# A change to a kernel

A Trainium2 kernel in Tile. Each change is traced through the code before it is run; then its result is given, and at the end why.

## The inputs

From the reference program:

~~~python
kernel_name = 'mk_prb_d2_jaxref_r8_9703f1'
~~~

The reference program's inputs, by name, type and shape:

~~~text
L0_attn_x: float32 [4, 256, 512]
L0_attn_Wq_d: float32 [512, 12]
L0_attn_bq_d: float32 [12]
L0_attn_W_qk: float32 [12, 128]
L0_attn_b_qk: float32 [128]
L0_attn_Wkv_d: float32 [512, 4]
L0_attn_bkv_d: float32 [4]
L0_attn_Wv_u: float32 [4, 512]
L0_attn_bv_u: float32 [512]
L0_attn_Wo: float32 [512, 512]
L0_attn_bo: float32 [512]
L0_ffn_W_gate: float16 [1792, 512]
L0_ffn_W_up: float16 [1792, 512]
L0_ffn_W_down: float16 [512, 1792]
L1_attn_in_proj_w: float32 [512, 2048]
L1_attn_conv_w: float32 [1024, 4]
L1_attn_conv_b: float32 [1024]
L1_attn_x_proj_w: float32 [64, 1024]
L1_attn_dt_proj_w: float32 [1024, 32]
L1_attn_dt_bias: float32 [1024]
L1_attn_A_log: float32 [1024, 16]
L1_attn_D_param: float32 [1024]
L1_attn_out_proj_w: float32 [512, 1024]
L1_attn_dt_ln_w: float32 [32]
L1_attn_B_ln_w: float32 [16]
L1_attn_C_ln_w: float32 [16]
L1_ffn_base_W: float32 [512, 512]
L1_ffn_router_W: float32 [8, 512]
L1_ffn_lora_A: float32 [8, 512, 16]
L1_ffn_lora_B: float32 [8, 16, 512]
~~~

## The kernel

This version passes the check below. Parts that the changes do not touch are left out, as marked.

~~~python
from contextlib import ExitStack
import concourse.bass as bass
import concourse.tile as tile
from concourse import mybir
from concourse._compat import with_exitstack
F16 = mybir.dt.float16
F32 = mybir.dt.float32
F32R = mybir.dt.float32r
AF = mybir.ActivationFunctionType
ALU = mybir.AluOpType
AX = mybir.AxisListType
PSUM = bass.MemoryType.PSUM
DRAM = bass.MemoryType.DRAM
P = 128
B, S, D = 4, 256, 512
T = B * S
NTB = T // P
HC = D // P
NH, KVL, QL = 32, 4, 12
M = 1792
MC = M // P
DIN, NST, KC, RK = 1024, 16, 4, 32
DC = DIN // P
NE, LR = 8, 16
NG = 4
LN_EPS = 1e-5
RMS_EPS = 1e-6
C_ID, C_REP, C_MK, C_MQ, C_REV, C_BLK, C_END = 0, 128, 256, 260, 264, 280, 344
V_CW, V_CB, V_DB, V_AL, V_D, V_END = 0, 4, 5, 6, 22, 23
@with_exitstack
def block_kernel(
    ctx: ExitStack,
# ... lines 33 to 43 left out
    inx_d: bass.AP,
    inz_d: bass.AP,
    vec_d: bass.AP,
    xp_d: bass.AP,
    dtw_d: bass.AP,
    lnw_d: bass.AP,
    ow_d: bass.AP,
    base_d: bass.AP,
    rl_d: bass.AP,
    lb_d: bass.AP,
    out_d: bass.AP,
):
    nc = tc.nc
    mm = nc.tensor.matmul
    keep = ctx.enter_context(tc.tile_pool(name="keep", bufs=1))
    x = keep.tile([P, NTB, D], F32, name="x")
    for tb in range(NTB):
        (nc.sync if tb % 2 == 0 else nc.scalar).dma_start(
            x[:, tb, :], x_d[tb * P : (tb + 1) * P, :]
        )
    cst = keep.tile([P, C_END], F32, name="cst")
    nc.sync.dma_start(cst, cst_d)
    ident = cst[:, C_ID : C_ID + P]
    rep = cst[:, C_REP : C_REP + P]
    eps = keep.tile([P, 2], F32, name="eps")
    nc.vector.memset(eps[:, 0:1], LN_EPS)
    nc.vector.memset(eps[:, 1:2], RMS_EPS)
    def layernorm_T(tbs, pool, psum, dst, bufs, split=None):
        n = len(tbs)
        mv = pool.tile([P, n, 2], F32, tag="ln_mv", name="mv", bufs=2)
        for i, tb in enumerate(tbs):
            st = pool.tile([P, 6], F32, tag="ln_st", name="st", bufs=2)
            nc.vector.bn_stats(st, x[:, tb, :])
            nc.vector.bn_aggr(mv[:, i, :], st)
        rs = pool.tile([P, n], F32, tag="ln_rs", name="rs", bufs=2)
        nc.scalar.activation(rs, mv[:, :, 1], AF.Sqrt, bias=eps[:, 0:1])
        nc.vector.reciprocal(rs, rs)
        for i, tb in enumerate(tbs):
            xn = pool.tile([P, D], F32, tag="ln_xn", name="xn", bufs=bufs)
            nc.vector.tensor_scalar(
                xn, x[:, tb, :], mv[:, i, 0:1], rs[:, i : i + 1], ALU.subtract, ALU.mult
            )
            pt = psum.tile([P, HC, P], F32, tag="mm", name="pt")
            for hc in range(HC):
                nc.tensor.transpose(pt[:, hc, :], xn[:, hc * P : (hc + 1) * P], ident)
            out = dst[:, :, i * P : (i + 1) * P]
            if i % 2 == 0:
                nc.vector.tensor_copy(out, pt)
            else:
                nc.scalar.copy(out, pt)
            if split is not None:
                hi, lo = (t[:, :, i * P : (i + 1) * P] for t in split)
# ... lines 96 to 103 stand in the diff
    ap1 = att.enter_context(tc.tile_pool(name="att", bufs=1, side="right"))
    wlat = ap1.tile([P, HC, QL + P], F32, name="wlat")
    nc.sync.dma_start(wlat, wlat_d)
    wqk = ap1.tile([QL, 1 + 2 * P], F32, name="wqk")
    nc.sync.dma_start(wqk, wqk_d)
    blat = ap1.tile([P, 3], F32, name="blat")
    nc.sync.dma_start(blat, blat_d)
    mat = l0.enter_context(tc.tile_pool(name="mat", bufs=1))
    m_att = mat.tile([P, 2, D], F32, name="m_att")
    with tc.tile_pool(name="fold", bufs=1) as fold:
        wvt = fold.tile([P, 4, P], F32, name="wvt")
        nc.scalar.dma_start(wvt, wvt_d)
        wo = fold.tile([P, 4, D], F32, name="wo")
        nc.scalar.dma_start(wo, wo_d)
        bo = fold.tile([1, D + P], F32, name="bo")
        nc.sync.dma_start(bo, bo_d)
        for hf in range(2):
            pm = psmm.tile([P, D], F32, tag="mm", name="pm")
            for c in range(2):
                mm(pm, lhsT=wvt[:, 2 * hf + c, :], rhs=wo[:, 2 * hf + c, :],
                   start=(c == 0), stop=(c == 1 and hf == 1))
# ... lines 125 to 132 stand in the diff
    nc.gpsimd.memset(zk, 0.0)
    mpl2 = []
    for i in range(2):
        t = ap1.tile([P, 2, 2, 4, 4, 8], F32, name=f"mpl{i}")
        nc.gpsimd.memset(t, 0.0)
        mpl2.append(t)
    def latents(th):
        tok = slice(th * 512, (th + 1) * 512)
        xnT = ap1.tile([P, HC, 512], F32, tag="xnT", name="xnT")
        xs = tuple(
            ffn.tile([P, HC, 512], F32R, tag=f"x{n}", name=f"x{n}") for n in ("hi", "lo")
        )
        layernorm_T(range(4 * th, 4 * th + 4), ap1, psmm, xnT, 2, xs)
        pc = psmm.tile([P, 512], F32, tag="mm", name="pc")
        for hc in range(HC):
            mm(pc[:QL, :], lhsT=wlat[:, hc, 0:QL], rhs=xnT[:, hc, :],
               start=(hc == 0), stop=(hc == HC - 1))
        cq = ap1.tile([QL, 512], F32, tag="cq", name="cq", bufs=2)
        nc.scalar.activation(cq, pc[:QL, :], AF.Identity, bias=wqk[:, 0:1])
        pk = psmm.tile([P, 512], F32, tag="mm", name="pk")
        for hc in range(HC):
            mm(pk, lhsT=wlat[:, hc, QL:], rhs=xnT[:, hc, :],
               start=(hc == 0), stop=(hc == HC - 1))
        nc.scalar.activation(kT[:, tok], pk, AF.Identity, bias=blat[:, 2:3])
        for hf in range(2):
            pq = psmm.tile([P, 512], F32, tag="mm", name="pq")
            mm(pq, lhsT=wqk[:, 1 + hf * P : 1 + (hf + 1) * P], rhs=cq, start=True, stop=True)
            nc.vector.tensor_scalar(
                q8[:, hf, tok], pq, blat[:, hf : hf + 1], 1.0 / KVL**0.5, ALU.add, ALU.mult
            )
        pz = psmm.tile([P, 4, 8], F32, tag="mm", name="pz")
        for i in range(4):
            nc.tensor.transpose(
                pz[:, i, :], kT[0:8, th * 512 + i * P : th * 512 + (i + 1) * P], ident[0:8, 0:8]
            )
        nc.vector.tensor_copy(zk[:, 4 * th : 4 * th + 4, 24:32], pz)
        return xs
    def scores_max(b):
        kbd = ap1.tile([P, 4, S], F32, tag="kbd", name="kbd")
        for h4 in range(4):
            nc.vector.tensor_scalar_mul(
                kbd[:, h4, :], kT[:, b * S : (b + 1) * S], cst[:, C_MK + h4 : C_MK + h4 + 1]
            )
        mpl = mpl2[b % 2]
        for qb in range(2):
            q0 = b * S + qb * P
            for hf in range(2):
                for gp in range(2):
                    for hp in range(2):
                        sc = pssc.tile([P, 2, 512], F32, tag="sc", name="sc")
                        for j in range(2):
                            r0 = 32 * (2 * gp + j)
                            mm(sc[:, j, :], lhsT=q8[r0 : r0 + 32, hf, q0 : q0 + P],
                               rhs=kbd[r0 : r0 + 32, 2 * hp : 2 * hp + 2, :],
                               start=True, stop=True)
                        nc.vector.tensor_reduce(
                            mpl[:, qb, hf, 2 * gp : 2 * gp + 2, 2 * hp : 2 * hp + 2, 4],
                            sc.rearrange("p j (h k) -> p j h k", h=2), AX.X, ALU.max,
                        )
        return mpl
    def attend(b, mpl):
        pm = psmm.tile([P, 2, S], F32, tag="mm", name="pmT")
        for hf in range(2):
            for qb in range(2):
                nc.tensor.transpose(
                    pm[:, hf, qb * P : (qb + 1) * P],
                    mpl[:, qb, hf].rearrange("p g h r -> p (g h r)"), ident,
                )
        qm = ap1.tile([P, 2, S], F32, tag="qm", name="qm", bufs=1)
        nc.vector.tensor_tensor(qm, pm, q8[:, :, b * S : (b + 1) * S], ALU.add)
        qbd = []
        for hf in range(2):
            t = ap1.tile([P, 4, S], F32, tag="qbd", name="qbd", bufs=2)
            for h4 in range(4):
                nc.vector.tensor_scalar_mul(
                    t[:, h4, :], qm[:, hf, :], cst[:, C_MQ + h4 : C_MQ + h4 + 1]
                )
            qbd.append(t)
        av = psav.tile([P, 2, S], F32, tag="av", name="av")
        def weighted(hf, gp, c, hp, pe):
            for j in range(2):
                r0 = 32 * (2 * gp + j)
                for i in range(2):
                    h4 = 2 * hp + i
                    mm(av[r0 : r0 + 32, hf, :],
                       lhsT=zk[:, 2 * b + c, 24 - 8 * h4 : 56 - 8 * h4],
                       rhs=pe[:, j, i * S : (i + 1) * S],
                       start=(c == 0 and h4 == 0), stop=(c == 1 and h4 == 3))
        last = None
        for hf in range(2):
            for gp in range(2):
                for c in range(2):
                    for hp in range(2):
                        sc = pssc.tile([P, 2, 512], F32, tag="sc", name="scT")
                        k0 = b * S + c * P
                        for j in range(2):
                            r0 = 32 * (2 * gp + j)
                            mm(sc[:, j, :], lhsT=kT[r0 : r0 + 32, k0 : k0 + P],
                               rhs=qbd[hf][r0 : r0 + 32, 2 * hp : 2 * hp + 2, :],
                               start=True, stop=True)
                        pe = ap1.tile([P, 2, 512], F32, tag="pe", name="pe", bufs=2)
                        nc.scalar.activation(pe, sc, AF.Exp)
                        if last is not None:
                            weighted(*last)
                        last = (hf, gp, c, hp, pe)
        weighted(*last)
        return av
    def normalize(b, av, o8n):
        o8 = ap1.tile([P, 2, S], F32, tag="o8", name="o8")
        nc.scalar.copy(o8, av)
        pd = psmm.tile([P, 2, S], F32, tag="mm", name="pden")
        mm(pd.rearrange("p a b -> p (a b)"), lhsT=rep, rhs=o8.rearrange("p a b -> p (a b)"),
           start=True, stop=True)
        rd = ap1.tile([P, 2, S], F32, tag="rd", name="rd")
        nc.vector.reciprocal(rd, pd)
        nc.vector.tensor_tensor(o8n[:, :, (b % 2) * S : (b % 2 + 1) * S], o8, rd, ALU.mult)
    def gate_up(th, m, xs, hs):
        wgu = []
        for k in range(2):
            t = ffn.tile([P, HC, P], F32R, tag="wgu", name="wgu", bufs=5)
            nc.gpsimd.dma_start(t, wgu_d[m, :, k])
            wgu.append(t)
        if th == 0 and m % 2 == 1:
            nc.gpsimd.dma_start(wd[:, m - 1 : m + 1, :], wd_d[:, m - 1 : m + 1, :])
        def product(k, name):
            ps = psmm.tile([P, 512], F32, tag="mm", name=name)
            for hc in range(HC):
                for j in range(2):
                    mm(ps, lhsT=wgu[k][:, hc, :], rhs=xs[j][:, hc, :],
                       start=(hc == 0 and j == 0), stop=(hc == HC - 1 and j == 1))
            return ps
        pg = product(0, "pg")
        g = ffn.tile([P, 512], F32, tag="g", name="g", bufs=2)
        nc.scalar.activation(g, pg, AF.Silu)
        pu = product(1, "pu")
# ... lines 268 to 275 stand in the diff
                mm(po, lhsT=o8n[:, hf, i * P : (i + 1) * P], rhs=m_att[:, hf, :],
                   start=(hf == 0), stop=False)
            for m in range(MC):
                for j in range(2):
                    mm(po, lhsT=hs[j][:, m, i * P : (i + 1) * P], rhs=wd[:, m, :],
                       start=False, stop=(m == MC - 1 and j == 1))
# ... lines 282 to 290 stand in the diff
            mpl = scores_max(b)
            for _ in range(2):
                gate_up(th, m, xs, hs)
                m += 1
            av = attend(b, mpl)
            for _ in range(3):
                gate_up(th, m, xs, hs)
                m += 1
            normalize(b, av, o8n)
            for _ in range(2):
# ... lines 301 to 489 stand in the diff
        nc.vector.reciprocal(m2, m2)
        nc.vector.scalar_tensor_tensor(sel, sel, 2.0, over(m2), ALU.mult, ALU.mult)
# ... lines 492 to 554 stand in the diff
        return np.zeros(shape, np.float32)
    def chunked(w, n=P):
        return w.reshape(-1, n, w.shape[1]).transpose(1, 0, 2)
    row = np.arange(P)
    hh, r, h4 = row // 8, row % 8, (row // 8) % 4
    cst = f32((P, C_END))
    cst[:, C_ID : C_ID + P] = np.eye(P)
    cst[:, C_REP : C_REP + P] = (r[:, None] == 4) & (hh[:, None] == hh[None, :])
    mask = h4[:, None] == np.arange(4)[None, :]
    cst[:, C_MK : C_MK + 4] = mask
    cst[:, C_MQ : C_MQ + 4] = np.where(r[:, None] == 4, -1.0, 1.0) * mask
    cst[:, C_REV : C_REV + 2 * NE] = np.tile(np.arange(NE, 0, -1), 2)[None, :]
    for a, z in ((0, RK), (RK, RK + NST), (RK + NST, RK + 2 * NST)):
        cst[a:z, C_BLK + a : C_BLK + z] = 1.0 / (z - a)
    wlat = f32((D, QL + P))
    wlat[:, :QL] = i["L0_attn_Wq_d"]
    wqk = f32((QL, 1 + 2 * P))
    wqk[:, 0] = i["L0_attn_bq_d"]
    blat = f32((P, 3))
    w4 = i["L0_attn_W_qk"].reshape(QL, 2, 16, KVL)
    b4 = i["L0_attn_b_qk"].reshape(2, 16, KVL)
    for k in range(KVL):
        wlat[:, QL + k :: 8] = i["L0_attn_Wkv_d"][:, k : k + 1]
        wqk[:, 1 + k :: 8] = w4[:, :, :, k].reshape(QL, 32)
        blat[k::8, 0:2] = b4[:, :, k].T
        blat[k::8, 2] = i["L0_attn_bkv_d"][k]
    blat[4::8, 2] = 1.0
    blat[5::8, 2] = 1.0
    wvt = f32((NH, 16, 16, 8))
    wv = i["L0_attn_Wv_u"].reshape(KVL, NH, 16)
    for h in range(NH):
        wvt[h, :, h % 16, :KVL] = wv[:, h, :].T
        wvt[h, :, h % 16, KVL] = i["L0_attn_bv_u"][h * 16 : (h + 1) * 16]
    bo = f32((1, D + P))
    bo[0, :D] = i["L0_attn_bo"]
    bo[0, D + 5] = 1.0
    wgu = np.stack([i["L0_ffn_W_gate"], i["L0_ffn_W_up"]])
    wgu = wgu.reshape(2, MC, P, HC, P).transpose(1, 4, 0, 3, 2)
    w_in = i["L1_attn_in_proj_w"].reshape(HC, P, 2, DC, P).transpose(2, 1, 3, 0, 4)
    vec = np.concatenate(
        [i["L1_attn_conv_w"], i["L1_attn_conv_b"][:, None], i["L1_attn_dt_bias"][:, None],
         i["L1_attn_A_log"], i["L1_attn_D_param"][:, None]], axis=1,
    )
    lora_a = i["L1_ffn_lora_A"].transpose(1, 0, 2).reshape(D, NE * LR)
    return {
        "x": i["L0_attn_x"].reshape(T, D),
        "cst": cst,
        "wlat": chunked(wlat),
        "wqk": wqk,
        "blat": blat,
        "wvt": wvt.reshape(4, P, P).transpose(1, 0, 2),
# ... lines 606 to 608 left out
        "wd": chunked(i["L0_ffn_W_down"].T),
        "inx": w_in[0],
        "inz": w_in[1],
        "vec": chunked(vec),
        "xp": chunked(i["L1_attn_x_proj_w"].T),
        "dtw": i["L1_attn_dt_proj_w"].T,
        "lnw": np.concatenate(
            [i["L1_attn_dt_ln_w"], i["L1_attn_B_ln_w"], i["L1_attn_C_ln_w"]]
        )[:, None],
        "ow": chunked(i["L1_attn_out_proj_w"].T),
        "base": chunked(i["L1_ffn_base_W"].T),
        "rl": chunked(np.concatenate([i["L1_ffn_router_W"].T, lora_a], axis=1)),
        "lb": i["L1_ffn_lora_B"].reshape(NE * LR, D),
    }
def kernel(**inputs):
# ... lines 624 to 629 left out
    for name, a in laid.items():
        a = np.ascontiguousarray(a)
        arrays[f"in_{name}"] = a
        args.append(
            nc.dram_tensor(f"in_{name}", a.shape, mybir.dt.from_np(a.dtype), kind="ExternalInput").ap()
        )
    args.append(nc.dram_tensor("out_0", (T, D), F32, kind="ExternalOutput").ap())
# ... lines 637 to 639 left out
    return r.results[0]["out_0"].reshape(B, S, D)
~~~

## The check

Each version is built for the chip and then run in the instruction-level simulator with its race detector on. The run must end, and the outputs must be finite and agree with the reference within bounds. A version can fail by a data race, a semaphore race, a deadlock, NaN or inf, wrong values, a read of memory that it has not written, or a refusal by the build. The simulator fills memory that was never written with NaN and refuses most reads of bytes that still belong to an earlier tile. Tile gives a tile its slot at its first write; tiles of one tag take their slots in the order in which the code first writes them, while other ready work may be reordered; a deadlock over slots is found when the kernel is built. The race detector takes semaphore waits and drains, with what follows from them, as order. Queue order serves between TensorE's matmuls and transposes, except in the row-tile case below; on another engine it does not order a compute instruction's write after an earlier compute instruction's read, whatever the distance. It also counts as data races, when nothing orders them, two engines on one PSUM bank and 32-partition quadrant, reads included; two matmuls from different row tiles of one tiling mode into one bank and quadrant; and two Pool instructions in which different Q7 cores both read or both write the same 16 partitions, the cores being counted from each operand's start partition. A wait on an engine's compute instruction covers its earlier compute instructions. Most reads of SBUF or PSUM bytes last written under another tensor's name are refused, padding included.

## Change 1, to the kernel above

~~~diff
--- before.py
+++ after.py
@@ -96,8 +96,8 @@
                 nc.scalar.copy(hi, pt)
                 nc.vector.tensor_tensor(lo, pt, hi.bitcast(F32), ALU.subtract)
     l0 = ctx.enter_context(ExitStack())
+    psmm = ctx.enter_context(tc.tile_pool(name="psmm", bufs=3, space=PSUM))
     ps0 = ExitStack()
-    psmm = ps0.enter_context(tc.tile_pool(name="psmm", bufs=3, space=PSUM))
     pssc = ps0.enter_context(tc.tile_pool(name="pssc", bufs=2, space=PSUM))
     psav = ps0.enter_context(tc.tile_pool(name="psav", bufs=1, space=PSUM))
     att = ExitStack()
@@ -125,8 +125,9 @@
             if hf == 0:
                 mm(pm, lhsT=bo[:, D : D + P], rhs=bo[:, 0:D], start=False, stop=True)
             nc.vector.tensor_copy(m_att[:, hf, :], pm)
-    ffn = l0.enter_context(tc.tile_pool(name="ffn", bufs=1))
-    wd = ffn.tile([P, MC, D], F32R, name="wd")
+    hid = l0.enter_context(tc.tile_pool(name="hid", bufs=1))
+    wd = hid.tile([P, MC, D], F32R, name="wd")
+    ffn = att.enter_context(tc.tile_pool(name="ffn", bufs=1))
     kT = ap1.tile([P, T], F32, name="kT")
     q8 = ap1.tile([P, 2, T], F32, name="q8")
     zk = ap1.tile([P, NTB, 56], F32, name="zk")
@@ -268,8 +269,8 @@
         nc.vector.tensor_tensor(g, g, pu, ALU.mult)
         nc.gpsimd.tensor_copy(hs[0][:, m, :], g)
         nc.vector.tensor_tensor(hs[1][:, m, :], g, hs[0][:, m, :].bitcast(F32), ALU.subtract)
-    def down(th, hs, o8n):
-        for i in range(4):
+    def down(th, hs, o8n, blocks):
+        for i in blocks:
             tb = 4 * th + i
             po = psmm.tile([P, D], F32, tag="mm", name="po")
             for hf in range(2):
@@ -282,9 +283,9 @@
             nc.vector.tensor_tensor(x[:, tb, :], x[:, tb, :], po, ALU.add)
     for th in range(2):
         xs = latents(th)
-        o8n = ffn.tile([P, 2, 512], F32, tag="o8n", name="o8n")
+        o8n = hid.tile([P, 2, 512], F32, tag="o8n", name="o8n")
         hs = tuple(
-            ffn.tile([P, MC, 512], F32R, tag=f"h{n}", name=f"h{n}") for n in ("hi", "lo")
+            hid.tile([P, MC, 512], F32R, tag=f"h{n}", name=f"h{n}") for n in ("hi", "lo")
         )
         m = 0
         for b in (2 * th, 2 * th + 1):
@@ -301,189 +302,258 @@
                 gate_up(th, m, xs, hs)
                 m += 1
         if th == 0:
-            down(th, hs, o8n)
+            down(th, hs, o8n, range(4))
     att.close()
+    ps0.close()
+    ctx.enter_context(tc.manual_schedule())
     w1 = ctx.enter_context(tc.tile_pool(name="w1", bufs=1, side="right"))
-    inx = w1.tile([P, DC, HC, P], F32, name="inx")
-    nc.sync.dma_start(inx, inx_d)
+    psx = ctx.enter_context(tc.tile_pool(name="psx", bufs=1, space=PSUM))
+    psy = ctx.enter_context(tc.tile_pool(name="psy", bufs=2, space=PSUM))
+    scr = ctx.enter_context(tc.tile_pool(name="scr", bufs=2, space=DRAM))
+    HALF = DC // 2
+    NP = DC // 2
+    NU = NST // NG
+    PER = DC * NU
+    xns, xcs, nrms, bcs, sts, dts, szs, rows = {}, {}, {}, {}, {}, {}, {}, {}
+    live = {}
+    def weights(d, c0):
+        t = w1.tile([P, 2, HC, P], F32, tag="w_in", name="w_in", bufs=3)
+        nc.sync.dma_start(t, d[:, c0 : c0 + 2])
+        return t
+    w_of = {}
+    w_of["x", 0, 0] = weights(inx_d, 0)
     vec = w1.tile([P, DC, V_END], F32, name="vec")
     nc.sync.dma_start(vec, vec_d)
+    w_of["x", 0, 1] = weights(inx_d, 2)
     xpw = w1.tile([P, DC, 64], F32, name="xpw")
     nc.sync.dma_start(xpw, xp_d)
     lnw = w1.tile([64, 1], F32, name="lnw")
     nc.sync.dma_start(lnw, lnw_d)
     dtw = w1.tile([RK, DIN], F32, name="dtw")
     nc.sync.dma_start(dtw, dtw_d)
-    inz = w1.tile([P, DC, HC, P], F32, name="inz")
-    nc.sync.dma_start(inz, inz_d)
-    bw = w1.tile([P, HC, D], F32, name="bw")
-    nc.sync.dma_start(bw, base_d)
-    rl = w1.tile([P, HC, NE + P], F32, name="rl")
-    nc.sync.dma_start(rl, rl_d)
-    lb = w1.tile([P, D], F32, name="lb")
-    nc.sync.dma_start(lb, lb_d)
-    ow = w1.tile([P, DC, D], F32, name="ow")
-    nc.sync.dma_start(ow, ow_d)
+    w_of["x", 0, 2] = weights(inx_d, 4)
     aneg = w1.tile([P, DC, NST], F32, name="aneg")
-    nc.scalar.activation(aneg, vec[:, :, V_AL : V_AL + NST], AF.Exp)
-    nc.vector.tensor_scalar_mul(aneg, aneg, -1.0)
-    down(1, hs, o8n)
-    ps0.close()
-    l0.close()
-    act = ctx.enter_context(tc.tile_pool(name="act", bufs=1))
-    psmm = ctx.enter_context(tc.tile_pool(name="psmm1", bufs=3, space=PSUM))
-    pss = ctx.enter_context(tc.tile_pool(name="pss", bufs=3, space=PSUM))
-    psy = ctx.enter_context(tc.tile_pool(name="psy", bufs=2, space=PSUM))
-    scr = ctx.enter_context(tc.tile_pool(name="scr", bufs=2, space=DRAM))
-    decay = []
-    for i in range(3):
-        t = act.tile([P, NG, S], F32, name=f"decay{i}")
-        nc.gpsimd.memset(t[:, :, 0:1], 0.0)
-        decay.append(t)
-    def normed(b):
-        xn = act.tile([P, HC, S], F32, tag="xn1T", name="xn1T", bufs=2)
-        layernorm_T((2 * b, 2 * b + 1), act, psmm, xn, 1)
-        return xn
-    def conv_pair(xn, xc, c0):
-        px = psmm.tile([P, 2, S], F32, tag="mm", name="px")
-        pad = act.tile([P, 2, KC - 1 + S], F32, tag="pad", name="pad")
-        acc = act.tile([P, 2, S], F32, tag="acc", name="acc")
-        nc.gpsimd.memset(pad[:, :, 0 : KC - 1], 0.0)
+    dgs = w1.tile([P, DC, P], F32, name="dgs")
+    pads = []
+    for i in range(2):
+        t = w1.tile([P, 2, KC - 1 + S], F32, name=f"pad{i}")
+        nc.gpsimd.memset(t[:, :, 0 : KC - 1], 0.0)
+        pads.append(t)
+    def exp_set():
+        nc.scalar.preload_act_table_set("natural_log_exp_and_others")
+    def ln_stats(b):
+        mv = w1.tile([P, 2, 2], F32, tag="mv1", name="mv1", bufs=2)
         for i in range(2):
-            for hc in range(HC):
-                mm(px[:, i, :], lhsT=inx[:, c0 + i, hc, :], rhs=xn[:, hc, :],
-                   start=(hc == 0), stop=(hc == HC - 1))
-        nc.scalar.copy(pad[:, :, KC - 1 :], px)
+            st = w1.tile([P, 6], F32, tag="st1", name="st1", bufs=2)
+            nc.vector.bn_stats(st, x[:, 2 * b + i, :])
+            nc.vector.bn_aggr(mv[:, i, :], st)
+        rs = w1.tile([P, 2], F32, tag="rsn", name="rsn", bufs=2)
+        nc.scalar.activation(rs, mv[:, :, 1], AF.Sqrt, bias=eps[:, 0:1])
+        exp_set()
+        live["ln", b] = mv, rs
+    def ln_scale(b):
+        mv, rs = live["ln", b]
+        nc.vector.reciprocal(rs, rs)
+        out = []
         for i in range(2):
-            v = vec[:, c0 + i, :]
-            nc.scalar.activation(acc[:, i, :], px[:, i, :], AF.Identity, bias=v[:, V_CB : V_CB + 1],
+            t = w1.tile([P, D], F32, tag="xnt", name="xnt", bufs=2)
+            nc.vector.tensor_scalar(
+                t, x[:, 2 * b + i, :], mv[:, i, 0:1], rs[:, i : i + 1], ALU.subtract, ALU.mult
+            )
+            out.append(t)
+        live["xnt", b] = out
+    def ln_turn(b, i):
+        pt = psmm.tile([P, HC, P], F32, tag="mm", name="pt")
+        for hc in range(HC):
+            nc.tensor.transpose(pt[:, hc, :], live["xnt", b][i][:, hc * P : (hc + 1) * P], ident)
+        live["pt", b, i] = pt
+    def ln_copy(b, i):
+        if i == 0:
+            xns[b] = w1.tile([P, HC, S], F32, tag="xn1T", name="xn1T", bufs=2)
+        nc.scalar.copy(xns[b][:, :, i * P : (i + 1) * P], live["pt", b, i])
+    def px_mm(b, p, i):
+        if i == 0:
+            live["px", b, p] = psmm.tile([P, 2, S], F32, tag="mm", name="px")
+        w, px = w_of["x", b, p], live["px", b, p]
+        for hc in range(HC):
+            mm(px[:, i, :], lhsT=w[:, i, hc, :], rhs=xns[b][:, hc, :],
+               start=(hc == 0), stop=(hc == HC - 1))
+    def conv_in(b, p):
+        px = live["px", b, p]
+        nc.scalar.copy(pads[p % 2][:, :, KC - 1 :], px)
+        for i in range(2):
+            v = vec[:, 2 * p + i, :]
+            nc.scalar.activation(px[:, i, :], px[:, i, :], AF.Identity, bias=v[:, V_CB : V_CB + 1],
                                  scale=v[:, V_CW + KC - 1 : V_CW + KC])
-            for k in range(KC - 1):
+    def conv_taps(b, p):
+        if p == 0:
+            xcs[b] = w1.tile([P, DC, S], F32, tag="xc", name="xc", bufs=2)
+        px = live["px", b, p]
+        for k in range(KC - 1):
+            for i in range(2):
                 nc.vector.scalar_tensor_tensor(
-                    acc[:, i, :], pad[:, i, k : k + S], v[:, V_CW + k : V_CW + k + 1],
-                    acc[:, i, :], ALU.mult, ALU.add,
+                    px[:, i, :] if k < KC - 2 else xcs[b][:, 2 * p + i, :],
+                    pads[p % 2][:, i, k : k + S],
+                    vec[:, 2 * p + i, V_CW + k : V_CW + k + 1],
+                    px[:, i, :], ALU.mult, ALU.add,
                 )
-        nc.scalar.activation(xc[:, c0 : c0 + 2, :], acc, AF.Silu)
-    def ssm_params(xc):
-        pp = pss.tile([P, S], F32, tag="s", name="pp")
-        for c in range(DC):
-            mm(pp[:64, :], lhsT=xpw[:, c, :], rhs=xc[:, c, :], start=(c == 0), stop=(c == DC - 1))
-        sp = act.tile([64, S], F32, tag="sp", name="sp")
-        nc.vector.tensor_copy(sp, pp[:64, :])
-        sq = act.tile([64, S], F32, tag="sq", name="sq")
-        nc.scalar.activation(sq, sp, AF.Square)
-        pq = pss.tile([P, S], F32, tag="s", name="pq1")
-        mm(pq[:64, :], lhsT=cst[:64, C_BLK : C_BLK + 64], rhs=sq, start=True, stop=True)
-        rs = act.tile([64, S], F32, tag="sq", name="rs1")
-        nc.scalar.activation(rs, pq[:64, :], AF.Sqrt, bias=eps[:64, 1:2])
+    def conv_silu(b, z=None):
+        nc.scalar.activation(xcs[b], xcs[b], AF.Silu)
+        if z is not None:
+            gate_silu(*z)
+        else:
+            exp_set()
+    def pp_mm(b, h):
+        if h == 0:
+            live["pp"] = psmm.tile([P, 2, S], F32, tag="mm", name="pp")
+        for c in range(h * HALF, (h + 1) * HALF):
+            mm(live["pp"][:64, 0, :], lhsT=xpw[:, c, :], rhs=xcs[b][:, c, :],
+               start=(c == 0), stop=(c == DC - 1))
+    def pp_square(b):
+        pp = live["pp"]
+        sq = w1.tile([64, S], F32, tag="sq", name="sq")
+        nc.scalar.activation(sq, pp[:64, 0, :], AF.Square)
+        mm(pp[:64, 1, :], lhsT=cst[:64, C_BLK : C_BLK + 64], rhs=sq, start=True, stop=True)
+        live["rs"] = w1.tile([64, S], F32, tag="sq", name="rs1")
+        nc.scalar.activation(live["rs"], pp[:64, 1, :], AF.Sqrt, bias=eps[:64, 1:2])
+        exp_set()
+    def pp_norm(b):
+        rs = live["rs"]
         nc.vector.reciprocal(rs, rs)
-        nrm = act.tile([64, S], F32, tag="nrm", name="nrm", bufs=2)
-        nc.vector.scalar_tensor_tensor(nrm, sp, lnw[:, 0:1], rs, ALU.mult, ALU.mult)
-        bc = scr.tile([2 * NST, S], F32, tag="bc", name="bc")
-        nc.sync.dma_start(bc, nrm[RK:, :])
-        rows = []
-        for g in range(NST // NG):
-            pair = []
-            for k in range(2):
-                t = act.tile([P, NG, S], F32, tag=f"bc{g}{k}", name=f"bc{g}{k}")
-                r0 = k * NST + g * NG
-                nc.sync.dma_start(t, bc[r0 : r0 + NG, :].partition_broadcast(P))
-                pair.append(t)
-            rows.append(pair)
-        return nrm, rows
-    def gates(xn, c0):
-        sz = act.tile([P, 2, S], F32, tag="sz", name="sz", bufs=2)
-        pz = psmm.tile([P, 2, S], F32, tag="mm", name="pz1")
+        nrms[b] = w1.tile([64, S], F32, tag="nrm", name="nrm")
+        nc.vector.scalar_tensor_tensor(
+            nrms[b], live["pp"][:64, 0, :], lnw[:, 0:1], rs, ALU.mult, ALU.mult
+        )
+        bcs[b] = scr.tile([2 * NST, S], F32, tag="bc", name="bc")
+        nc.sync.dma_start(bcs[b], nrms[b][RK:, :])
+    def row(b, g, k, pool):
+        t = pool.tile([P, NG, S], F32, tag=f"bc{g}{k}", name=f"bc{g}{k}")
+        r0 = k * NST + g * NG
+        nc.sync.dma_start(t, bcs[b][r0 : r0 + NG, :].partition_broadcast(P))
+        rows[b, g, k] = t
+    def step_in(b, h, q):
+        if q == 0:
+            dts[b, h] = w1.tile([P, HALF, S], F32, tag="dt", name="dt", bufs=2)
+            live["u"] = w1.tile([P, HALF, S], F32, tag="u", name="u")
+        pd = psmm.tile([P, 2, S], F32, tag="mm", name="pdt")
         for i in range(2):
-            for hc in range(HC):
-                mm(pz[:, i, :], lhsT=inz[:, c0 + i, hc, :], rhs=xn[:, hc, :],
-                   start=(hc == 0), stop=(hc == HC - 1))
-        nc.scalar.activation(sz, pz, AF.Silu)
-        return sz
-    def steps(nrm, xc, c0):
-        pd = pss.tile([P, 2, S], F32, tag="s", name="pdt")
-        u = act.tile([P, 2, S], F32, tag="u", name="u")
-        dt = act.tile([P, 2, S], F32, tag="dt", name="dt", bufs=2)
-        dg = act.tile([P, 2, P], F32, tag="dg", name="dg", bufs=2)
+            c = h * HALF + 2 * q + i
+            mm(pd[:, i, :], lhsT=dtw[:, c * P : (c + 1) * P], rhs=nrms[b][0:RK, :],
+               start=True, stop=True)
         for i in range(2):
-            c = c0 + i
-            db = vec[:, c, V_DB : V_DB + 1]
-            mm(pd[:, i, :], lhsT=dtw[:, c * P : (c + 1) * P], rhs=nrm[0:RK, :],
-               start=True, stop=True)
-            nc.scalar.activation(u[:, i, :], pd[:, i, :], AF.Abs, bias=db)
-            nc.scalar.activation(dt[:, i, :], pd[:, i, :], AF.Relu, bias=db)
-            nc.gpsimd.tensor_scalar(
-                dg[:, i, :], ident, vec[:, c, V_D : V_D + 1], 1.0, ALU.mult, ALU.mult
-            )
-        nc.scalar.preload_act_table_set("natural_log_exp_and_others")
+            j = 2 * q + i
+            db = vec[:, h * HALF + j, V_DB : V_DB + 1]
+            nc.scalar.activation(live["u"][:, j, :], pd[:, i, :], AF.Abs, bias=db)
+            nc.scalar.activation(dts[b, h][:, j, :], pd[:, i, :], AF.Relu, bias=db)
+    def step_exp(b, h):
+        u = live["u"]
         nc.scalar.activation(u, u, AF.Exp, scale=-1.0)
-        lw = act.tile([P, 2, S], F32, tag="lw", name="lw")
-        nc.scalar.activation(lw, u, AF.Ln, bias=1.0)
-        e = act.tile([P, 2, S], F32, tag="e", name="e")
-        nc.gpsimd.tensor_scalar(e, u, 1.0, -1.0, ALU.add, ALU.add)
-        nc.gpsimd.tensor_tensor(e, u, e, ALU.subtract)
-        nc.gpsimd.tensor_tensor(e, e, lw, ALU.add)
-        nc.gpsimd.tensor_tensor(dt, dt, e, ALU.add)
-        du = act.tile([P, 2, S], F32, tag="du", name="du", bufs=2)
-        nc.gpsimd.tensor_tensor(du, dt, xc[:, c0 : c0 + 2, :], ALU.mult)
-        return dt, du, dg
-    turn = [0]
-    def scan_chunk(rows, dt, du, dg, xc, sz, c):
-        y = psy.tile([P, S], F32, tag="y", name="y")
-        dt, du, dg = dt[:, c % 2, :], du[:, c % 2, :], dg[:, c % 2, :]
-        mm(y, lhsT=dg, rhs=xc[:, c, :], start=True, stop=False)
-        for g in range(NST // NG):
-            da = decay[turn[0] % len(decay)]
-            turn[0] += 1
-            for n in range(NG):
-                k = g * NG + n
-                nc.scalar.activation(da[:, n, 1:], dt[:, 1:], AF.Exp,
-                                     scale=aneg[:, c, k : k + 1])
-            bx = act.tile([P, NG, S], F32, tag="bx", name="bx", bufs=3)
-            nc.vector.tensor_tensor(
-                bx, rows[g][0], du.unsqueeze(1).to_broadcast([P, NG, S]), ALU.mult
-            )
-            h = act.tile([P, NG, S], F32, tag="h", name="h", bufs=2)
-            nc.vector.tensor_tensor_scan(
-                h.rearrange("p n t -> p (n t)"), da.rearrange("p n t -> p (n t)"),
-                bx.rearrange("p n t -> p (n t)"), 0.0, ALU.mult, ALU.add,
-            )
-            nc.vector.tensor_tensor(bx, h, rows[g][1], ALU.mult)
-            for n in range(NG):
-                mm(y, lhsT=ident, rhs=bx[:, n, :], start=False,
-                   stop=(g == NST // NG - 1 and n == NG - 1))
-        nc.vector.tensor_tensor(xc[:, c, :], y, sz[:, c % 2, :], ALU.mult)
-    def experts(b, xn):
-        ml = act.tile([P, 2, NE + P], F32, tag="ml", name="ml")
-        for i in range(2):
-            pr = pss.tile([P, S], F32, tag="s", name="pr")
-            for hc in range(HC):
-                mm(pr[:, : NE + P], lhsT=xn[:, hc, i * P : (i + 1) * P], rhs=rl[:, hc, :],
-                   start=(hc == 0), stop=(hc == HC - 1))
-            nc.scalar.copy(ml[:, i, :], pr[:, : NE + P])
-        lg = ml[:, :, 0:NE]
-        rev = cst[:, C_REV : C_REV + 2 * NE].rearrange("p (i e) -> p i e", e=NE)
-        m1 = act.tile([P, 2], F32, tag="m1", name="m1")
-        ex = act.tile([P, 2, NE], F32, tag="ex", name="ex")
-        sel = act.tile([P, 2, NE], F32, tag="sel", name="sel")
-        t = act.tile([P, 2, NE], F32, tag="t", name="t")
-        m2 = act.tile([P, 2], F32, tag="m2", name="m2")
-        def over(v):
-            return v.unsqueeze(2).to_broadcast([P, 2, NE])
+        live["lw"] = w1.tile([P, HALF, S], F32, tag="lw", name="lw")
+        nc.scalar.activation(live["lw"], u, AF.Ln, bias=1.0)
+    def step_one(b, h):
+        live["e"] = w1.tile([P, HALF, S], F32, tag="e", name="e")
+        nc.vector.tensor_scalar(live["e"], live["u"], 1.0, -1.0, ALU.add, ALU.add)
+    def step_out(b, h, q, k):
+        s = slice(2 * q, 2 * q + 2)
+        e, dt = live["e"][:, s, :], dts[b, h][:, s, :]
+        if k == 0:
+            nc.gpsimd.tensor_tensor(e, live["u"][:, s, :], e, ALU.subtract)
+        elif k == 1:
+            nc.gpsimd.tensor_tensor(e, e, live["lw"][:, s, :], ALU.add)
+        else:
+            nc.gpsimd.tensor_tensor(dt, dt, e, ALU.add)
+    def step_x(b, p):
+        du = psx.tile([P, 2, S], F32, tag="du", name="du")
+        q = 2 * (p % (NP // 2))
+        nc.vector.tensor_tensor(
+            du, dts[b, p // (NP // 2)][:, q : q + 2, :], xcs[b][:, 2 * p : 2 * p + 2, :], ALU.mult
+        )
+        live["du", b, p] = du
+    def pz_mm(b, p, i):
+        if i == 0:
+            live["pz", b, p] = psmm.tile([P, 2, S], F32, tag="mm", name="pz1")
+        w, pz = w_of["z", b, p], live["pz", b, p]
+        for hc in range(HC):
+            mm(pz[:, i, :], lhsT=w[:, i, hc, :], rhs=xns[b][:, hc, :],
+               start=(hc == 0), stop=(hc == HC - 1))
+    def gate_silu(b, h):
+        for q in range(2):
+            p = h * (NP // 2) + q
+            szs[b, p] = act.tile([P, 2, S], F32, tag="sz", name="sz", bufs=4)
+            nc.scalar.activation(szs[b, p], live["pz", b, p], AF.Silu)
+        exp_set()
+    def decays(u):
+        b, c, g = u // PER, u % PER // NU, u % NU
+        da = decay[u % len(decay)]
+        for n in range(NG):
+            k = g * NG + n
+            nc.scalar.activation(da[:, n, 1:], dts[b, c // HALF][:, c % HALF, 1:], AF.Exp,
+                                 scale=aneg[:, c, k : k + 1])
+    def scan(u):
+        b, c, g = u // PER, u % PER // NU, u % NU
+        da = decay[u % len(decay)]
+        du = live["du", b, c // 2][:, c % 2, :]
+        bx = psx.tile([P, NG, S], F32, tag="bx", name="bx")
+        nc.vector.tensor_tensor(
+            bx, rows[b, g, 0], du.unsqueeze(1).to_broadcast([P, NG, S]), ALU.mult
+        )
+        h = act.tile([P, NG, S], F32, tag="h", name="h", bufs=2)
+        nc.vector.tensor_tensor_scan(
+            h.rearrange("p n t -> p (n t)"), da.rearrange("p n t -> p (n t)"),
+            bx.rearrange("p n t -> p (n t)"), 0.0, ALU.mult, ALU.add,
+        )
+        hc = act.tile([P, NG, S], F32, tag="hc", name="hc", bufs=3)
+        nc.gpsimd.tensor_tensor(hc, h, rows[b, g, 1], ALU.mult)
+        live["hc", u] = hc
+    def states_sum(u):
+        b, c, g = u // PER, u % PER // NU, u % NU
+        if g == 0:
+            live["y", b, c] = psy.tile([P, 2, S], F32, tag="y", name="y")
+        y, hc = live["y", b, c], live.pop(("hc", u))
+        for j in range(2):
+            mm(y, lhsT=ident, rhs=hc[:, 2 * j : 2 * j + 2, :],
+               start=(g == 0 and j == 0), stop=(g == NU - 1 and j == 1))
+        if g == 0:
+            mm(y[:, 0, :], lhsT=dgs[:, c, :], rhs=xcs[b][:, c, :], start=False, stop=False)
+    def gate(b, c):
+        y = live.pop(("y", b, c))
+        ys = act.tile([P, S], F32, tag="ys", name="ys")
+        nc.vector.tensor_reduce(ys, y.rearrange("p a s -> p s a"), AX.X, ALU.add)
+        nc.vector.tensor_tensor(xcs[b][:, c, :], ys, szs[b, c // 2][:, c % 2, :], ALU.mult)
+    def router(b, i):
+        if i == 0:
+            live["ml"] = act.tile([P, 2, NE + P], F32, tag="ml", name="ml")
+        pr = psmm.tile([P, NE + P], F32, tag="mm", name="pr")
+        for hc in range(HC):
+            mm(pr, lhsT=xns[b][:, hc, i * P : (i + 1) * P], rhs=rl[:, hc, :],
+               start=(hc == 0), stop=(hc == HC - 1))
+        nc.scalar.copy(live["ml"][:, i, :], pr)
+    m1 = w1.tile([P, 2], F32, name="m1")
+    m2 = w1.tile([P, 2], F32, name="m2")
+    b2 = w1.tile([P, 2], F32, name="b2")
+    ex = w1.tile([P, 2, NE], F32, name="ex")
+    sel = w1.tile([P, 2, NE], F32, name="sel")
+    sel2 = w1.tile([P, 2, NE], F32, name="sel2")
+    best = w1.tile([P, 2, NE], F32, name="best")
+    rev = cst[:, C_REV : C_REV + 2 * NE].rearrange("p (i e) -> p i e", e=NE)
+    def over(v):
+        return v.unsqueeze(2).to_broadcast([P, 2, NE])
+    def first_of(out, val, top):
+        nc.vector.tensor_reduce(top, val, AX.X, ALU.max)
+        nc.vector.tensor_tensor(out, val, over(top), ALU.is_equal)
+        nc.vector.tensor_tensor(out, out, rev, ALU.mult)
+        nc.vector.tensor_reduce(m1, out, AX.X, ALU.max)
+        nc.vector.tensor_tensor(out, out, over(m1), ALU.is_equal)
+    def route_exp(b):
+        lg = live["ml"][:, :, 0:NE]
         nc.vector.tensor_reduce(m1, lg, AX.X, ALU.max)
         nc.vector.tensor_tensor(ex, lg, over(m1), ALU.subtract)
         nc.scalar.activation(ex, ex, AF.Exp)
-        def first_of(out, val, best):
-            nc.vector.tensor_reduce(best, val, AX.X, ALU.max)
-            nc.vector.tensor_tensor(out, val, over(best), ALU.is_equal)
-            nc.vector.tensor_tensor(out, out, rev, ALU.mult)
-            nc.vector.tensor_reduce(m1, out, AX.X, ALU.max)
-            nc.vector.tensor_tensor(out, out, over(m1), ALU.is_equal)
+    def route_pick(b):
         first_of(sel, ex, m2)
-        nc.vector.scalar_tensor_tensor(t, sel, -4.0, ex, ALU.mult, ALU.add)
-        sel2 = act.tile([P, 2, NE], F32, tag="sel2", name="sel2")
-        b2 = act.tile([P, 2], F32, tag="b2", name="b2")
-        first_of(sel2, t, b2)
+        nc.vector.scalar_tensor_tensor(best, sel, -4.0, ex, ALU.mult, ALU.add)
+        first_of(sel2, best, b2)
+    def route_weigh(b):
         nc.vector.tensor_tensor(sel, sel, sel2, ALU.add)
         nc.vector.tensor_tensor(sel, sel, ex, ALU.mult)
         nc.vector.tensor_tensor(m2, m2, b2, ALU.add)
@@ -492,63 +562,206 @@
         mid = act.tile([P, 2, NE, LR], F32, tag="mid", name="mid")
         for i in range(2):
             nc.vector.tensor_tensor(
-                mid[:, i], ml[:, i, NE:].rearrange("p (e r) -> p e r", r=LR),
+                mid[:, i], live["ml"][:, i, NE:].rearrange("p (e r) -> p e r", r=LR),
                 sel[:, i, :].unsqueeze(2).to_broadcast([P, NE, LR]), ALU.mult,
             )
-        pt = pss.tile([P, S], F32, tag="s", name="pt1")
+        live["mid"] = mid
+    def expert_turn(b):
+        pt = psmm.tile([P, S], F32, tag="mm", name="pt1")
         for i in range(2):
             nc.tensor.transpose(
-                pt[:, i * P : (i + 1) * P], mid[:, i].rearrange("p e r -> p (e r)"), ident
+                pt[:, i * P : (i + 1) * P], live["mid"][:, i].rearrange("p e r -> p (e r)"), ident
             )
-        mt = act.tile([P, S], F32, tag="mt", name="mt")
-        nc.scalar.copy(mt, pt)
+        live["mt"] = act.tile([P, S], F32, tag="mt", name="mt")
+        nc.scalar.copy(live["mt"], pt)
+    def dense(b, i, k):
+        if k == 0:
+            live["po", i] = psmm.tile([P, D], F32, tag="mm", name="po1")
+        po = live["po", i]
+        for hc in (2 * k, 2 * k + 1):
+            mm(po, lhsT=xns[b][:, hc, i * P : (i + 1) * P], rhs=bw[:, hc, :],
+               start=(hc == 0), stop=False)
+    def expert_out(b, i):
+        mm(live["po", i], lhsT=live["mt"][:, i * P : (i + 1) * P], rhs=lb, start=False, stop=True)
+    def add_x(b, i):
+        tb = 2 * b + i
+        nc.vector.tensor_tensor(x[:, tb, :], x[:, tb, :], live["po", i], ALU.add)
+    def out_mm(b, i, c):
+        if c == 0:
+            live["yo", i] = psmm.tile([P, D], F32, tag="mm", name="po2")
+        mm(live["yo", i], lhsT=xcs[b][:, c, i * P : (i + 1) * P], rhs=ow[:, c, :],
+           start=(c == 0), stop=(c == DC - 1))
+    def out_x(b, i):
+        tb = 2 * b + i
+        nc.vector.tensor_tensor(x[:, tb, :], x[:, tb, :], live["yo", i], ALU.add)
+        nc.sync.dma_start(out_d[tb * P : (tb + 1) * P, :], x[:, tb, :])
+    def load_x(b, p):
+        w_of["x", b, p] = weights(inx_d, 2 * p)
+    def load_z(b, p):
+        w_of["z", b, p] = weights(inz_d, 2 * p)
+    ln_stats(0)
+    down(1, hs, o8n, [0])
+    ln_scale(0)
+    nc.scalar.activation(aneg, vec[:, :, V_AL : V_AL + NST], AF.Exp)
+    for i in range(2):
+        ln_turn(0, i)
+        ln_copy(0, i)
+    nc.vector.tensor_scalar_mul(aneg, aneg, -1.0)
+    for c in range(DC):
+        nc.gpsimd.tensor_scalar(
+            dgs[:, c, :], ident, vec[:, c, V_D : V_D + 1], 1.0, ALU.mult, ALU.mult
+        )
+    for p in range(NP):
         for i in range(2):
-            tb = 2 * b + i
-            po = psmm.tile([P, D], F32, tag="mm", name="po1")
-            mm(po, lhsT=mt[:, i * P : (i + 1) * P], rhs=lb, start=True, stop=False)
-            for hc in range(HC):
-                mm(po, lhsT=xn[:, hc, i * P : (i + 1) * P], rhs=bw[:, hc, :],
-                   start=False, stop=(hc == HC - 1))
-            nc.vector.tensor_tensor(x[:, tb, :], x[:, tb, :], po, ALU.add)
-    def finish(b, yg):
+            px_mm(0, p, i)
+        conv_in(0, p)
+        conv_taps(0, p)
+        if p == 0:
+            load_x(0, 3)
+        elif p < 3:
+            load_z(0, p - 1)
+    conv_silu(0)
+    down(1, hs, o8n, [1])
+    pp_mm(0, 0)
+    pp_mm(0, 1)
+    pp_square(0)
+    pp_norm(0)
+    down(1, hs, o8n, [2])
+    for q in range(2):
+        step_in(0, 0, q)
+    step_exp(0, 0)
+    step_one(0, 0)
+    for q in range(2):
+        for k in range(3):
+            step_out(0, 0, q, k)
+    row(0, 0, 0, w1)
+    row(0, 0, 1, w1)
+    down(1, hs, o8n, [3])
+    l0.close()
+    act = ctx.enter_context(tc.tile_pool(name="act", bufs=1))
+    decay = []
+    for i in range(3):
+        t = act.tile([P, NG, S], F32, name=f"decay{i}")
+        nc.gpsimd.memset(t[:, :, 0:1], 0.0)
+        decay.append(t)
+    for g in range(1, NU):
+        for k in range(2):
+            row(0, g, k, act)
+    bw = act.tile([P, HC, D], F32, name="bw")
+    rl = act.tile([P, HC, NE + P], F32, name="rl")
+    lb = act.tile([P, D], F32, name="lb")
+    ow = act.tile([P, DC, D], F32, name="ow")
+    for p in range(2):
         for i in range(2):
-            tb = 2 * b + i
-            po = psmm.tile([P, D], F32, tag="mm", name="po2")
-            for c in range(DC):
-                mm(po, lhsT=yg[:, c, i * P : (i + 1) * P], rhs=ow[:, c, :],
-                   start=(c == 0), stop=(c == DC - 1))
-            nc.vector.tensor_tensor(x[:, tb, :], x[:, tb, :], po, ALU.add)
-            nc.sync.dma_start(out_d[tb * P : (tb + 1) * P, :], x[:, tb, :])
-    def new_xc():
-        return act.tile([P, DC, S], F32, tag="xc", name="xc", bufs=2)
-    xn, xc = normed(0), new_xc()
-    for c in range(0, DC, 2):
-        conv_pair(xn, xc, c)
-    nrm, rows = ssm_params(xc)
-    ready = steps(nrm, xc, 0)
+            pz_mm(0, p, i)
+    nc.sync.dma_start(rl, rl_d)
+    nc.sync.dma_start(bw, base_d)
+    nc.sync.dma_start(lb, lb_d)
+    nc.sync.dma_start(ow, ow_d)
+    gate_silu(0, 0)
+    step_x(0, 0)
+    at = {}
+    def put(b, s, f, *a):
+        at.setdefault(b * PER + s, []).append((f, a))
     for b in range(B):
-        more = b + 1 < B
-        if more:
-            xn_next, xc_next = normed(b + 1), new_xc()
-        for c in range(0, DC, 2):
-            sz = gates(xn, c)
-            now = ready
-            if c + 2 < DC:
-                ready = steps(nrm, xc, c + 2)
-            if more and c < DC // 2:
-                conv_pair(xn_next, xc_next, 2 * c)
-                conv_pair(xn_next, xc_next, 2 * c + 2)
-            if c == DC // 2:
-                experts(b, xn)
-                if more:
-                    nrm_next, rows_next = ssm_params(xc_next)
-            if more and c + 2 == DC:
-                ready = steps(nrm_next, xc_next, 0)
+        nxt = b + 1
+        if b:
             for i in range(2):
-                scan_chunk(rows, *now, xc, sz, c + i)
-        finish(b, xc)
-        if more:
-            xn, xc, nrm, rows = xn_next, xc_next, nrm_next, rows_next
+                for c in range(DC):
+                    put(b, 4 * i + c // 2, out_mm, b - 1, i, c)
+                put(b, 4 * i + 5, out_x, b - 1, i)
+        put(b, 1, step_in, b, 1, 0)
+        put(b, 2, step_in, b, 1, 1)
+        put(b, 3, step_exp, b, 1)
+        put(b, 4, step_one, b, 1)
+        for q in range(2):
+            for k in range(3):
+                put(b, 5 + 3 * q + k, step_out, b, 1, q, k)
+        put(b, 10, load_z, b, 2)
+        put(b, 12, load_z, b, 3)
+        for p in (2, 3):
+            for i in range(2):
+                put(b, 9 + 2 * p + i, pz_mm, b, p, i)
+        if nxt == B:
+            put(b, 17, gate_silu, b, 1)
+        else:
+            put(b, 1, ln_stats, nxt)
+            put(b, 2, ln_scale, nxt)
+            put(b, 3, ln_turn, nxt, 0)
+            put(b, 4, ln_copy, nxt, 0)
+            put(b, 4, ln_turn, nxt, 1)
+            put(b, 5, ln_copy, nxt, 1)
+            for p in range(NP):
+                put(b, 2 + 2 * p, load_x, nxt, p)
+                for i in range(2):
+                    put(b, 6 + 2 * p + i, px_mm, nxt, p, i)
+                put(b, 8 + 2 * p, conv_in, nxt, p)
+                put(b, 9 + 2 * p, conv_taps, nxt, p)
+            put(b, 17, conv_silu, nxt, (b, 1))
+            put(b, 18, pp_mm, nxt, 0)
+            put(b, 19, pp_mm, nxt, 1)
+            put(b, 20, pp_square, nxt)
+            put(b, 21, pp_norm, nxt)
+            put(b, 22, step_in, nxt, 0, 0)
+            put(b, 23, step_in, nxt, 0, 1)
+            put(b, 23, step_exp, nxt, 0)
+            put(b, 24, step_one, nxt, 0)
+            for q in range(2):
+                for k in range(3):
+                    put(b, 24 + 3 * q + k, step_out, nxt, 0, q, k)
+            put(b, 26, load_z, nxt, 0)
+            put(b, 28, load_z, nxt, 1)
+            for p in range(2):
+                for i in range(2):
+                    put(b, 28 + 2 * p + i, pz_mm, nxt, p, i)
+            put(nxt, 0, gate_silu, nxt, 0)
+            for g in range(NU):
+                put(b, PER - NU + 1 + g, row, nxt, g, 0, w1 if g == 0 else act)
+                put(b, PER - NU + 1 + g, row, nxt, g, 1, w1 if g == 0 else act)
+        e = 0 if nxt < B else -14
+        put(b, e + 19, router, b, 0)
+        put(b, e + 20, router, b, 1)
+        put(b, e + 21, route_exp, b)
+        put(b, e + 22, route_pick, b)
+        put(b, e + 23, route_weigh, b)
+        put(b, e + 24, expert_turn, b)
+        put(b, e + 24, dense, b, 0, 0)
+        put(b, e + 25, dense, b, 0, 1)
+        put(b, e + 26, dense, b, 1, 0)
+        put(b, e + 27, dense, b, 1, 1)
+        put(b, e + 27, expert_out, b, 0)
+        put(b, e + 27, expert_out, b, 1)
+        put(b, e + 28, add_x, b, 0)
+        put(b, e + 28, add_x, b, 1)
+    total = B * PER
+    late = []
+    decays(0)
+    decays(1)
+    for u in range(total + 2):
+        if u + 2 < total:
+            decays(u + 2)
+        for f, a in at.get(u, ()):
+            f(*a)
+        if u < total:
+            scan(u)
+        if u % (2 * NU) == 2 * NU - 1 and u + 1 < total:
+            step_x((u + 1) // PER, (u + 1) % PER // (2 * NU))
+        last = u - 2
+        if last >= 0 and last % NU == NU - 1:
+            c = last % PER // NU
+            gate(last // PER, c)
+            if last // PER == B - 1:
+                late.append(c)
+        if late and u >= total - PER + 18:
+            c = late.pop(0)
+            for i in range(2):
+                out_mm(B - 1, i, c)
+        if 1 <= u <= total:
+            states_sum(u - 1)
+    for i in range(2):
+        for c in late:
+            out_mm(B - 1, i, c)
+        out_x(B - 1, i)
 def _layout(i):
     import numpy as np
     def f32(shape):
~~~

### Trace

1. Hunks, in order.
- psmm (tag `mm`, 3 banks) moves to `ctx`, ahead of `ps0`.
- `wd`, `o8n`, `hhi`, `hlo` go to `hid`, inside `l0`. `ffn` (`xhi`, `xlo`, `wgu`, `g`) goes into `att`.
- `down` takes a list of blocks.
- The second layer becomes small functions under `tc.manual_schedule()`, with pools w1, psx, psy, scr and act. `du` and `bx` move to PSUM, the C product goes to Pool, and y becomes `[P,2,S]`.
- Router scratch becomes named tiles. Base matmuls come before the LoRA one.
- A table `at` of 32 steps per batch drives everything, with `late` for the last output projection.

2. Pool nesting. Left holds keep, mat, hid, ffn; right holds ap1. `att.close()` pops ffn, then ap1, each on top of its side. `ps0.close()` pops psav and pssc above psmm. `l0.close()` comes after `down(1, hs, o8n, [3])`, the last reader of wd, hs, o8n and m_att. `xs` has no reader after `att.close()`. Closed.

3. PSUM space. psmm has 3 banks. In psx, `du` is 2*256*4 = 2 KiB, one bank, and `bx` is 4*256*4 = 4 KiB, two banks. psy has 2. The sum is 8, exactly the size of PSUM.

4. SBUF space. w1: w_in 12288, xc 16384, u/lw/e 12288, xn1T 8192, dt 8192, bc00 and bc01 8192, dtw, dgs and xnt 4096 each, pads 4144, xpw 2048, sq and nrm 2048, vec 736, aneg 512, small ones about 500; about 87.8 KB. act: decay 12288, six rows 24576, ow 16384, hc 12288, bw, sz and h 8192 each, rl 2176, lb 2048, ys, mid and mt 3072, ml 1088; 98496. With keep (about 17.8 KB) the sum is about 204100 of about 212,800. The earlier phase (keep, mat, hid 90112, w1) is about 199800. Both fit, nearly 9 KB spare at the tighter one.

5. Operand legality. Does Pool touch PSUM? `hc` reads h and rows, `step_out` reads e, u, lw and dt, and dgs reads ident and vec; all are SBUF. Does a Vector instruction take two PSUM tensors? `bx` takes rows and du; the scan takes da and bx; the taps take pads and px; `pp_norm` takes pp and rs; `step_x` takes dts and xcs. One PSUM input at most each, and every PSUM output is fp32, a 4-byte dtype, as the Trainium skill's PSUM page requires. Closed.

6. psmm slots: can a fourth `mm` tile be first written before one of three is released? Middle batch b=1. It enters with pz(1,0) and pz(1,1) live. Step 0 runs `gate_silu` first (put by the previous pass of the loop), freeing both, then yo0. Steps 1 and 2: yo0 and pdt. Step 3: yo0 and pt. Step 4: yo1 makes three; `ln_copy` frees pt before the second `ln_turn`, three again. Step 5: `out_x` frees yo0 and `ln_copy` frees pt. Step 8: yo1, px0, px1. Step 9: `out_x` frees yo1 and the taps free px0. Step 13: px2, px3, pz2, then the taps free px2. Step 15: px3, pz2, pz3, then px3 is freed. Step 17 frees both pz. Steps 19 and 20: pp and pr. Step 21 frees pp. Step 24: pt1, copied, then po0. Step 26: po1. Step 28: pz0 is third, then both `add_x`. Never four.

7. The same for the last batch, with e=-14. Step 5: `out_x` frees yo0, then pr beside yo1. Step 9 frees yo1. Steps 10 to 12: po0, po1. Step 13: pz2 is third. Step 14 frees both po. Step 15: pz3; step 17 frees the pz tiles. From u=114 the two po2 tiles are alone. Batch 0 has no po2, and its first two pz tiles were consumed before the loop. No slot deadlock.

8. w_in, three slots. The prologue loads x0, x1, x2; x3 after `px_mm` of pair 0, z0 after pair 1, z1 after pair 2. In the loop, loads at 2, 4, 6 fill three; x0 ends at 7, x3 loads at 8; x1 ends at 9, z2 at 10; x2 ends at 11, z3 at 12; x3 ends at 13 and z3 at 16. z0 and z1 of the next batch load at 26 and 28 and are read at 28 to 31. Closed.

9. Other rotating tags.
- xc, 2 slots: batch b+1 is first written at step 9; the last `out_mm` of b-1 is at step 7.
- dt, 2 slots: (b,1) at step 1, while (b-1,1) was last read by `decays` at iteration 29 of b-1; (b+1,0) at 22, while (b,0) ended at 13.
- nrm, 1 slot: rewritten at 21, last read by `step_in` at 2.
- sz, 4 slots: three live at step 17 and three at step 0.
- du: `step_x` runs after the last `scan` of the pair.
- rows: reloaded at 29, 30, 31, 32, each one step after its last scan.
All freed by earlier instructions.

10. Are values ready? `decays(32)` runs at iteration 30; `step_out` ends at 29. `decays(16)` runs at 14; `step_out(b,1)` ends at 10. rows g=3 arrives at step 0 of the next batch and is read at step 3. `decay[(u+2)%3]` was last read by scan(u-1). Column 0 stays zero from the memset. Closed.

11. The y group. `states_sum` with g=0, j=0 starts over all 512 columns; later writes accumulate, and the dgs one adds D*x into half 0. After g=3, `gate` sums the halves. The gate of c is at iteration 4c+5, before that iteration's `states_sum(4c+4)`, and after the dgs read at 4c+1 and `step_x`; the in-place write to xcs destroys nothing needed. The router and base product read xns, not xcs.

12. Shared banks: pp. The second matmul starts into `pp[:64, 1]`; by the Trainium skill's PSUM page a first matmul clears bits, not data, and the half-0 group has ended, so `pp_norm` reads intact values. `conv_in` rewrites px after its copy to pads; with taps k=0,1 in px and k=2 into xcs, that equals the old sum. Same-bank pairs of engines within one tile are serialized by Tile's tracker.

13. Softplus: `step_one` gives (u+1)-1, then u-e, plus lw, plus dt, the old formula. Routing uses m1 as scratch only after `ex` is formed. `expert_out` at 27 follows `dense(b,1,1)` and the copy of mt at 24, and carries the stop.

14. Tail. Gates of batch 3 fall at u=101, 105, ..., 129. From 114 one c is popped per iteration: 0 to 4 by 118, then 5 at 121, 6 at 125, 7 at 129, after its gate in the same iteration. `range(total + 2)` ends at 129 and `states_sum(127)` is at 128. Order of c is 0 to 7, so start and stop are right, and `out_x` follows.

15. Weighing. No definite fault. The riskiest access is the first write of `mm` tiles at steps 4, 13 and 28 with three live, closed by the order of `put` calls, such as `put(b, 4, ln_copy, nxt, 0)` before `put(b, 4, ln_turn, nxt, 1)`. What remains is how the manual schedule behaves in the build, which no printed line contradicts. The forecast is a pass.

Verdict before the run: it passes the check (chance of passing: 85 in 100).

### Result

The version passed the check. It also gave the right result on a Trainium2 chip.

## Why change 1 passed

A near version deadlocked:

~~~text
DeadlockException: Deadlock detected!
Tile po1_5272 (needed by I-5273, InstMatmult from kernel.py::581) is waiting for a slot of tag 'mm' of pool 'psmm' (bufs=3); all of that tag's slots are held by po1_5237, po2_4901, po2_4903.
If the tiles on a line above must be live at the same time, raise bufs= for their tag or give some of them another tag.
  line 843, in kernel: with tile.TileContext(nc) as tc:
~~~

From that version to this one (the hunks that bear on the fault; one other is left out):

~~~diff
--- before.py
+++ after.py
@@ -718,19 +719,21 @@
                 put(b, PER - NU + 1 + g, row, nxt, g, 0, w1 if g == 0 else act)
                 put(b, PER - NU + 1 + g, row, nxt, g, 1, w1 if g == 0 else act)
-        put(b, 19, router, b, 0)
-        put(b, 20, router, b, 1)
-        put(b, 21, route_exp, b)
-        put(b, 22, route_pick, b)
-        put(b, 23, route_weigh, b)
-        put(b, 24, expert_turn, b)
-        put(b, 24, dense, b, 0, 0)
-        put(b, 25, dense, b, 0, 1)
-        put(b, 26, dense, b, 1, 0)
-        put(b, 27, dense, b, 1, 1)
-        put(b, 27, expert_out, b, 0)
-        put(b, 27, expert_out, b, 1)
-        put(b, 28, add_x, b, 0)
-        put(b, 28, add_x, b, 1)
+        e = 0 if nxt < B else -14
+        put(b, e + 19, router, b, 0)
+        put(b, e + 20, router, b, 1)
+        put(b, e + 21, route_exp, b)
+        put(b, e + 22, route_pick, b)
+        put(b, e + 23, route_weigh, b)
+        put(b, e + 24, expert_turn, b)
+        put(b, e + 24, dense, b, 0, 0)
+        put(b, e + 25, dense, b, 0, 1)
+        put(b, e + 26, dense, b, 1, 0)
+        put(b, e + 27, dense, b, 1, 1)
+        put(b, e + 27, expert_out, b, 0)
+        put(b, e + 27, expert_out, b, 1)
+        put(b, e + 28, add_x, b, 0)
+        put(b, e + 28, add_x, b, 1)
     total = B * PER
+    late = []
     decays(0)
     decays(1)
@@ -748,11 +751,15 @@
             c = last % PER // NU
             gate(last // PER, c)
-            if last // PER == B - 1 and c < DC - 1:
-                for i in range(2):
-                    out_mm(B - 1, i, c)
+            if last // PER == B - 1:
+                late.append(c)
+        if late and u >= total - PER + 18:
+            c = late.pop(0)
+            for i in range(2):
+                out_mm(B - 1, i, c)
         if 1 <= u <= total:
             states_sum(u - 1)
     for i in range(2):
-        out_mm(B - 1, i, DC - 1)
+        for c in late:
+            out_mm(B - 1, i, c)
         out_x(B - 1, i)
 def _layout(i):
~~~

The place that decides is tag `mm`, three slots, in the last batch. `e = 0 if nxt < B else -14` puts the expert tiles at steps 5 to 14. `late and u >= total - PER + 18` keeps both `po2` tiles of batch 3 unwritten until u = 114, after `add_x` (step 14) has freed both `po1` and `gate_silu` (step 17, u = 113) both `pz1`.

The near version called `out_mm(B - 1, i, c)` at the first gate, u = 101, and held both accumulators until `out_x` at the end. Its experts came later: `dense(b, 0, 0)` at step 24 took the third slot and `dense(b, 1, 0)` at step 26 needed a fourth. `po1_5237` frees only after `expert_out(b, 0)`, queued on TensorE behind that blocked matmul. That matches the message: `po1_5272` waits while `po1_5237`, `po2_4901` and `po2_4903` hold the tag. The deciding rules, slots per tag taken at the first write and TensorE's order under `tc.manual_schedule()`, come from the message, the stated Tile behaviour and the code.

Starting at u = 114 also avoids reusing `live["yo", 1]` while batch 2 still accumulates through it; the near version rebinds it at step 5, a second fault, not run.

The trace in hindsight. The forecast was right. Steps 6, 7 and 14 decided it: no fourth `mm` tile, the experts of batch 3 finished by step 14, and its two `po2` tiles opened only at u = 114. Step 15 still rested partly on a guess about how `tc.manual_schedule()` behaves in the build; the pass settles that doubt for this kernel. The chip's right result is separate evidence that the values hold there.

To carry over. When a hand-written schedule keeps PSUM accumulators open across steps, count the live tiles of their tag at every first write, the last batch apart, and check that no release sits behind the waiting matmul on TensorE.
